# Vector engine: the last output combination of each unit is deferred into the following unit's step

A Trainium2 kernel in raw Bass, reviewed for correctness before it was run.

## The reference

~~~python
import numpy as np
import jax
import jax.numpy as jnp
def _softmax(x, axis=-1):
    return jax.nn.softmax(x, axis=axis)
def _gelu(x):
    return jax.nn.gelu(x, approximate=True)
def _silu(x):
    return jax.nn.silu(x)
def _sigmoid(x):
    return jax.nn.sigmoid(x)
def _layernorm(x, axis=-1, eps=1e-05):
    m = jnp.mean(x, axis=axis, keepdims=True)
    v = jnp.var(x, axis=axis, keepdims=True)
    return (x - m) / jnp.sqrt(v + eps)
def _scatter_add(tgt, idx, src, axis=0):
    return tgt.at[idx].add(src)
def _segment_sum(src, seg, n):
    return jax.ops.segment_sum(src, seg, n)
kernel_name = 'mk_conv_preact_d1_conv_nchw128_r4_14a504'
def setup_inputs(seed: int=0):
    np.random.seed(seed)
    _w = jnp.asarray
    def _rec_inputs():
        import jax
        import jax.numpy as jnp
        _gk = jax.random.key(seed)
        x = -0.0003957 + 1 * jax.random.normal(jax.random.fold_in(_gk, 1), (32, 32, 56, 56), jnp.float32)
        return x
    x = _rec_inputs()
    def _L0_conv_setup():
        import jax, jax.numpy as jnp
        import numpy as np
        DILATED_KS = (7, 7)
        SCALING = 1.0
        GROUPS = 1
        STRIDE = (1, 1)
        PADDING = (3, 3)
        def construct_kernel(weight, P):
            Hk, Wk = DILATED_KS
            lim_h, lim_w = (Hk // 2, Wk // 2)
            O, Cg, K = weight.shape
            ph = jnp.clip(P[0] * SCALING, -lim_h, lim_h) + lim_h
            pw = jnp.clip(P[1] * SCALING, -lim_w, lim_w) + lim_w
            ih = jnp.floor(ph).astype(jnp.int32)
            iw = jnp.floor(pw).astype(jnp.int32)
            rh = ph - ih
            rw = pw - iw
            cidx = jnp.broadcast_to(jnp.arange(Cg)[:, None], (Cg, K))
            kern = jnp.zeros((O, Cg, Hk, Wk), dtype=weight.dtype)
            corners = [(0, 0, (1 - rh) * (1 - rw)), (0, 1, (1 - rh) * rw), (1, 0, rh * (1 - rw)), (1, 1, rh * rw)]
            for di, dj, frac in corners:
                kern = kern.at[:, cidx, ih + di, iw + dj].add(weight * frac[None], mode='drop')
            return kern
        key = jax.random.key(seed)
        k1, k2, k3, k4 = jax.random.split(key, 4)
        x = jax.random.normal(k1, (32, 32, 56, 56), dtype=jnp.float32)
        weight = jax.random.normal(k2, (32, 32, 9), dtype=jnp.float32) * 0.05
        P = jax.random.normal(k3, (2, 32, 9), dtype=jnp.float32)
        bias = jax.random.normal(k4, (32,), dtype=jnp.float32) * 0.05
        return {'x': x, 'weight': weight, 'P': P, 'bias': bias}
    _L0_conv_all = _L0_conv_setup()
    _L0_conv_in = {k: v for k, v in _L0_conv_all.items() if k in ('weight', 'P', 'bias')}
    del _L0_conv_all
    return {'x': x, 'L0_conv_weight': _L0_conv_in['weight'], 'L0_conv_P': _L0_conv_in['P'], 'L0_conv_bias': _L0_conv_in['bias']}
def reference(x, L0_conv_weight, L0_conv_P, L0_conv_bias):
    import jax
    import jax.numpy as jnp
    def _L0_conv_ref(x, weight, P, bias):
        import jax, jax.numpy as jnp
        import numpy as np
        DILATED_KS = (7, 7)
        SCALING = 1.0
        GROUPS = 1
        STRIDE = (1, 1)
        PADDING = (3, 3)
        def construct_kernel(weight, P):
            Hk, Wk = DILATED_KS
            lim_h, lim_w = (Hk // 2, Wk // 2)
            O, Cg, K = weight.shape
            ph = jnp.clip(P[0] * SCALING, -lim_h, lim_h) + lim_h
            pw = jnp.clip(P[1] * SCALING, -lim_w, lim_w) + lim_w
            ih = jnp.floor(ph).astype(jnp.int32)
            iw = jnp.floor(pw).astype(jnp.int32)
            rh = ph - ih
            rw = pw - iw
            cidx = jnp.broadcast_to(jnp.arange(Cg)[:, None], (Cg, K))
            kern = jnp.zeros((O, Cg, Hk, Wk), dtype=weight.dtype)
            corners = [(0, 0, (1 - rh) * (1 - rw)), (0, 1, (1 - rh) * rw), (1, 0, rh * (1 - rw)), (1, 1, rh * rw)]
            for di, dj, frac in corners:
                kern = kern.at[:, cidx, ih + di, iw + dj].add(weight * frac[None], mode='drop')
            return kern
        kern = construct_kernel(weight, P)
        out = jax.lax.conv_general_dilated(x, kern, window_strides=STRIDE, padding=[(PADDING[0], PADDING[0]), (PADDING[1], PADDING[1])], dimension_numbers=('NCHW', 'OIHW', 'NCHW'), feature_group_count=GROUPS)
        return out + bias[None, :, None, None]
    def _gn(v, G=32, eps=1e-05):
        B_, C_, H_, W_ = v.shape
        g = v.reshape(B_, G, C_ // G, H_, W_)
        m = jnp.mean(g, axis=(2, 3, 4), keepdims=True)
        s = jnp.var(g, axis=(2, 3, 4), keepdims=True)
        return ((g - m) / jnp.sqrt(s + eps)).reshape(v.shape)
    def _ln_c(v, eps=1e-06):
        m = jnp.mean(v, axis=1, keepdims=True)
        s = jnp.var(v, axis=1, keepdims=True)
        return (v - m) / jnp.sqrt(s + eps)
    def _ln_t(v, eps=1e-05):
        m = jnp.mean(v, axis=-1, keepdims=True)
        s = jnp.var(v, axis=-1, keepdims=True)
        return (v - m) / jnp.sqrt(s + eps)
    def _to_tokens(v):
        B_, C_, H_, W_ = v.shape
        return v.reshape(B_, C_, H_ * W_).transpose(0, 2, 1)
    def _from_tokens(t, like):
        B_, C_, H_, W_ = like.shape
        return t.transpose(0, 2, 1).reshape(B_, C_, H_, W_)
    x = x + _L0_conv_ref(_gn(x), L0_conv_weight, L0_conv_P, L0_conv_bias)
    return x
_drawn_inputs = setup_inputs
def setup_inputs(seed=0):
    import zlib
    import numpy as np
    out = dict(_drawn_inputs(seed))
    spreads = {}
    factors = {}
    for name, (base, spread) in spreads.items():
        noise = np.random.default_rng([zlib.crc32(name.encode()), seed]).standard_normal(out[name].shape)
        drawn = base * np.exp(spread * noise) if base else spread * noise
        out[name] = jnp.asarray(drawn.astype(out[name].dtype))
    for name, factor in factors.items():
        out[name] = (out[name] * factor).astype(out[name].dtype)
    return out
~~~

## The kernel before

This version passed the check below.

~~~python
import concourse.bass as bass
from concourse import mybir
from contextlib import ExitStack
BATCH, CH, SIDE = 32, 32, 56
TAPS = 7
POINTS = 9
GROUPS = 4
ROWS = SIDE // GROUPS
PER = 2
UNITS = BATCH // PER
PLANE = ROWS * SIDE
PAD = TAPS // 2
WPAD = 64
QW = SIDE // 4
QS = QW + 1
N = PER * ROWS * QW
SLOTS = ROWS + 1
XLINES = PER * SLOTS
HALF = 64
X_SCALE = 256.0
W_SCALE = 2048.0
EPS = 1e-5
RING = 4
WINDOW = (2, 1, 0, 3)
STREAMS = [(1, 1), (1, 0), (1, 2), (0, 1), (0, 0), (0, 2), (2, 1), (2, 0), (2, 2)]
NS = len(STREAMS)
BATCHES = [(0, 1), (1, 2), (3, 1), (4, 2), (6, 1), (7, 2)]
THIRDS = 3
DIFFS = 4
NORMS = 2
OUTS = 7
NEWTON = 5
DMA = 16
LOAD = PER * GROUPS * DMA
SHIFTS = GROUPS * DMA
CHUNKS = 3
CP = CH * CHUNKS
def build(nc, x, weight, P, bias, out):
    fp32 = mybir.dt.float32
    fp16 = mybir.dt.float16
    i32 = mybir.dt.int32
    ALU = mybir.AluOpType
    ACT = mybir.ActivationFunctionType
    AX = mybir.AxisListType
    ctx = ExitStack()
    with ctx:
        def sb(name, shape, dt):
            return ctx.enter_context(nc.sbuf_tensor(name, shape, dt))
        def ps(name, shape):
            return ctx.enter_context(nc.psum_tensor(name, shape, fp32))
        def sem(name):
            return ctx.enter_context(nc.semaphore(name))
        xraw = sb("xraw", [128, RING * PER, PLANE], fp32)
        junk = sb("junk", [128, 2, PER, PLANE], fp16)
        moments = sb("moments", [128, 2 * PER], fp32)
        ssq = moments[:, 0:PER]
        xsum = moments[:, PER:2 * PER]
        negmean = sb("negmean", [128, PER], fp32)
        var = sb("var", [128, PER], fp32)
        rinv = sb("rinv", [128, PER], fp32)
        rtmp = sb("rtmp", [128, PER], fp32)
        scale = sb("scale", [128, PER], fp32)
        offset = sb("offset", [128, PER], fp32)
        xn = sb("xn", [128, 2, 2, XLINES, WPAD // 2], fp32)
        d = sb("d", [128, 2, XLINES, WPAD // 2], fp32)
        e = sb("e", [128, 3, 2, XLINES, QS], fp32)
        xs = sb("xs", [128, 2, NS, 2, SLOTS, QS, PER], fp16)
        xb = sb("xb", [128, 2, NS, 2, SLOTS, QS, PER], fp16)
        m11 = sb("m11", [128, N], fp32)
        eo = sb("eo", [128, N, 2], fp32)
        part = sb("part", [128, 2, N, 2], fp32)
        result = sb("result", [128, 2, PER * PLANE], fp32)
        wnat = sb("wnat", [CH, CH * POINTS], fp32)
        pts = sb("pts", [CP, 2, CHUNKS], fp32)
        offs = sb("offs", [CP, 24], fp32)
        hat = sb("hat", [CP, CHUNKS, 24], fp32)
        ident = sb("ident", [CH, CH], fp32)
        eye = sb("eye", [128, 128], fp32)
        fold = sb("fold", [128, 128], fp32)
        own = sb("own", [CP, CH], fp32)
        diag = sb("diag", [CP, CHUNKS, 16, CH], fp32)
        cols = sb("cols", [CP, CHUNKS, 8, CH], fp32)
        kern = sb("kern", [128, 4, 2, 2, HALF], fp32)
        sums4 = sb("sums4", [128, 5, 2, 2, HALF], fp32)
        w = sb("w", [128, 2, NS, 2, 2, HALF], fp16)
        wmax = sb("wmax", [CH, 1], fp32)
        srow = sb("srow", [1, 5], fp32)
        scales = sb("scales", [128, 3], fp32)
        biascol = sb("biascol", [128, 1], fp32)
        ones = sb("ones", [1, 128], fp32)
        unused = sb("unused", [1, 1], fp32)
        zeros = sb("zeros", [128, 512], fp16)
        ps_eo = ps("ps_eo", [128, 2, 512])
        ps_x = ps("ps_x", [128, 2, 512])
        ps_y = ps("ps_y", [128, 2, 512])
        ps_s = ps("ps_s", [128, 512])
        ps_stat = ps("ps_stat", [128, 512])
        var_ps = ps_stat[:, 0:PER]
        mean_ps = ps_stat[:, PER:2 * PER]
        x_loaded = [sem(f"x_loaded_{r}") for r in range(RING)]
        stored = [sem("stored_even"), sem("stored_odd")]
        weights_loaded = sem("weights_loaded")
        points_loaded = sem("points_loaded")
        bias_loaded = sem("bias_loaded")
        shifted = [[sem(f"shifted_{'even' if par == 0 else 'odd'}_{b}") for b in range(THIRDS)] for par in range(2)]
        sum_ready = sem("sum_ready")
        negmean_ready = sem("negmean_ready")
        ssq_ready = sem("ssq_ready")
        folded = sem("folded")
        var_ready = sem("var_ready")
        rinv_ready = sem("rinv_ready")
        newton = sem("newton")
        normalised = sem("normalised")
        last_group_normalised = sem("last_group_normalised")
        differenced = sem("differenced")
        hi_ready = sem("hi_ready")
        lo_ready = sem("lo_ready")
        conv_done = sem("conv_done")
        m11_ready = sem("m11_ready")
        seeded = sem("seeded")
        combined = sem("combined")
        eye_built = sem("eye_built")
        own_built = sem("own_built")
        fold_built = sem("fold_built")
        offs_built = sem("offs_built")
        ones_built = sem("ones_built")
        ident_built = sem("ident_built")
        zeros_built = sem("zeros_built")
        xn_zeroed = sem("xn_zeroed")
        ends_zeroed = sem("ends_zeroed")
        edges_zeroed = sem("edges_zeroed")
        hats = sem("hats")
        diag_ready = sem("diag_ready")
        cols_ready = sem("cols_ready")
        weights_turned = sem("weights_turned")
        wmax_ready = sem("wmax_ready")
        wmax_row = sem("wmax_row")
        srow_step = sem("srow_step")
        scales_in_psum = sem("scales_in_psum")
        scales_ready = sem("scales_ready")
        kern_in_psum = sem("kern_in_psum")
        kern_ready = sem("kern_ready")
        filt_summed = sem("filt_summed")
        whi_ready = sem("whi_ready")
        wlo_ready = sem("wlo_ready")
        marked = sem("marked")
        block = ctx.enter_context(nc.Block())
        def image(r, m):
            return xraw[:, r * PER + m, :]
        def dram_rows(t, u, m, g):
            return t[bass.ds(u * PER + m, 1), :, GROUPS - 1 - g::GROUPS, :].rearrange("m c n w -> (m c) n w")
        def fetch(queue, u, r, m, g):
            queue.dma_start(image(r, m)[32 * g:32 * g + 32, :].rearrange("c (n w) -> c n w", w=SIDE),
                            dram_rows(x, u, m, g)).then_inc(x_loaded[r], DMA)
        def mean_fold(u):
            return 2 * u + 1
        def var_fold(u):
            return 2 * u + 2
        def put(queue, u, par, m, g):
            queue.dma_start(dram_rows(out, u, m, g),
                            result[32 * g:32 * g + 32, par, PLANE * m:PLANE * (m + 1)].rearrange(
                                "c (n w) -> c n w", w=SIDE)).then_inc(stored[par], DMA)
        def last_store(queue, first):
            queue.wait_ge(combined, OUTS * UNITS)
            for m in range(PER):
                for g in (first, first + 2):
                    put(queue, UNITS - 1, (UNITS - 1) % 2, m, g)
        def width(s):
            return QS - 1 if STREAMS[s] in ((1, 1), (1, 2), (2, 1), (2, 2)) else QS
        def stream(s, par, count):
            i, j = STREAMS[s]
            if j != 1:
                return e[:, i].rearrange("p s (m n) q -> p s m (n q)", m=PER)
            src = xn[:, par, 0] if i == 1 else d[:, i // 2]
            return src[:, :, 1:2 * width(s):2].rearrange("p (m n) q -> p m n q", m=PER)
        def halves(par, n, s, count):
            if count == 1:
                return xs[:, par, s, n, :, 0:width(s)].rearrange("p n q m -> p m n q")
            return xs[:, par, s:s + count, n].rearrange("p s n q m -> p s m (n q)")
        def both(ap, step):
            return bass.AP(tensor=ap.tensor, offset=ap.offset, ap=[ap.ap[0], [step, 2], *ap.ap[1:]])
        def bank(s):
            if s in (0, 3):
                return ps_s[:, 0:N]
            if s == 6:
                return ps_eo[:, 1, 0:N]
            return {1: ps_eo, 4: ps_x, 7: ps_y}[s - (s % 3 == 2)][:, (s % 3) - 1, 0:N]
        def pair_of(t):
            return t[:, :, 0:N].rearrange("p k n -> p n k")
        def two_phases(flat, k):
            return flat.rearrange("p (n k) -> p n k", k=4)[:, :, k::2]
        SUMS = [((1, 2), 0, 1), ((3, 4), 3, 3)]
        PURE = [(0, 4), (1, 7)]
        def filters(n):
            if n == 0:
                return sums4[:, 4:5], slice(0, 1)
            if n == 1:
                return sums4[:, 0:2], slice(1, 3)
            if n == 2:
                return kern[:, 0::2], slice(4, 6)
            if n == 3:
                return sums4[:, 2:4], slice(3, 7, 3)
            return kern[:, 1::2], slice(7, 9)
        FILTER_STEPS = 5
        FILTER_OF = (1, 2, 2, 4, 3, 3, 4, 5, 5)
        def flat(ap):
            return ap.rearrange("p s a b c -> p s (a b c)")
        @block.sync
        def _(sp):
            def load(u, r, groups=range(GROUPS)):
                for m in range(PER):
                    for g in groups:
                        fetch(sp, u, r, m, g)
            def store(u, par):
                sp.wait_ge(combined, OUTS * u + OUTS)
                for m in range(PER):
                    for g in range(GROUPS):
                        put(sp, u, par, m, g)
            load(0, 0, (0, 1))
            load(1, 1)
            sp.dma_start(biascol[:, :], bias.rearrange("(a c b) -> a c b", a=1, b=1)
                         .broadcast_to([GROUPS, CH, 1])).then_inc(bias_loaded, DMA)
            load(2, 2)
            load(3, 3)
            with sp.Fori(0, UNITS // RING - 1) as it:
                for h in range(RING):
                    u = it * RING + h
                    sp.wait_ge(seeded, 2 * u + 2)
                    sp.wait_ge(last_group_normalised, NORMS * u + NORMS)
                    load(u + RING, h)
                    store(u, h % 2)
            for u in range(UNITS - RING, UNITS - 1):
                store(u, u % 2)
            last_store(sp, 0)
            for par in range(2):
                sp.wait_ge(stored[par], LOAD * (UNITS // 2))
        @block.scalar
        def _(act):
            for m in range(PER):
                for g in (2, 3):
                    fetch(act, 0, 0, m, g)
            act.wait_ge(ones_built, 1)
            act.activation(unused[:, :], ones[:, 0:1], ACT.Abs_reciprocal_sqrt)
            def sums(u, r, nth):
                act.wait_ge(x_loaded[r], LOAD * (nth + 1))
                if not isinstance(u, int) or u > 0:
                    act.wait_ge(folded, mean_fold(u - 1))
                for m in range(PER):
                    last = act.activation(junk[:, r % 2, m, :], image(r, m), ACT.Identity, accum_out=xsum[:, m:m + 1])
                last.then_inc(sum_ready, 1)
            def squares(u, r):
                act.wait_ge(negmean_ready, u + 1)
                if not isinstance(u, int) or u > 0:
                    act.wait_ge(folded, var_fold(u - 1))
                for m in range(PER):
                    last = act.activation(junk[:, r % 2, m, :], image(r, m), ACT.Square, bias=negmean[:, m:m + 1],
                                          accum_out=ssq[:, m:m + 1])
                last.then_inc(ssq_ready, 1)
            def root(u):
                act.wait_ge(var_ready, u + 1)
                act.activation(rinv[:, :], var[:, :], ACT.Abs_reciprocal_sqrt).then_inc(rinv_ready, 1)
            def normalise(u, r, first=False):
                act.wait_ge(newton, NEWTON * (u + 1))
                if not first:
                    act.wait_ge(differenced, DIFFS * (u - 1))
                    act.wait_ge(hi_ready, NS * (u - 1))
                    act.wait_ge(lo_ready, NS * (u - 1))
                for m in range(PER):
                    act.activation(xn[0:96, r % 2, :, SLOTS * m + 1:SLOTS * m + 1 + ROWS, 1:1 + SIDE // 2],
                                   image(r, m)[0:96, :].rearrange("p (n w k) -> p k n w", n=ROWS, k=2),
                                   ACT.Identity, bias=offset[0:96, m:m + 1],
                                   scale=scale[0:96, m:m + 1]).then_inc(normalised, 1)
            def high(u, par, s, count, first=False):
                if s == 0:
                    act.wait_ge(normalised, NORMS * (u + 1))
                    act.wait_ge(last_group_normalised, NORMS * (u + 1))
                else:
                    act.wait_ge(differenced, DIFFS * u + {1: 1, 3: 2, 4: 3, 6: 2, 7: 4}[s])
                if not first:
                    act.wait_ge(conv_done, NS * (u - 2) + s + count)
                act.activation(halves(par, 0, s, count), stream(s, par, count), ACT.Copy).then_inc(hi_ready, count)
            def middle(u, first=False):
                act.wait_ge(conv_done, NS * u + 1)
                if not first:
                    act.wait_ge(combined, OUTS * (u - 1) + 1)
                act.activation(m11[:, :], bank(0), ACT.Identity, bias=biascol[:, 0:1],
                               scale=scales[:, 1:2]).then_inc(m11_ready, 1)
            def seed(u, r, k, first=False):
                if first:
                    act.wait_ge(marked, k + 1)
                else:
                    act.wait_ge(combined, OUTS * (u - 1) + (4, 7)[k])
                photo = xraw[:, PER * r:PER * (r + 1), :].rearrange("p m (n k) -> p m n k", k=4)[:, :, :, k::2]
                act.activation(pair_of((ps_x, ps_y)[k]).rearrange("p (n m) k -> p m n k", m=PER), photo,
                               ACT.Copy, scale=scales[:, 2:3]).then_inc(seeded, 1)
            def step(u, h, nth, nxt, stats, early, first=False, second=False):
                a = 1 - h % 2
                if nxt:
                    high(u + 1, a, *BATCHES[0], first=first)
                    high(u + 1, a, *BATCHES[1], first=first)
                middle(u, first)
                seed(u, h, 0, first)
                if stats:
                    squares(u + 2, (h + 2) % RING)
                if nxt:
                    for batch in BATCHES[2:]:
                        high(u + 1, a, *batch, first=first)
                seed(u, h, 1, first)
                if stats:
                    root(u + 2)
                if early:
                    sums(u + 3, (h + 3) % RING, nth)
                if stats:
                    normalise(u + 2, (h + 2) % RING)
            sums(0, 0, 0)
            squares(0, 0)
            root(0)
            act.wait_ge(xn_zeroed, 6)
            normalise(0, 0, first=True)
            def filter_high(n):
                act.wait_ge(filt_summed, (3, 1, 0, 2, 0)[n])
                act.wait_ge(kern_ready, 2)
                src, dst = filters(n)
                act.activation(flat(w[:, 0, dst]), flat(src), ACT.Copy).then_inc(whi_ready, 1)
            act.wait_ge(edges_zeroed, 2)
            high(0, 0, *BATCHES[0], first=True)
            filter_high(0)
            filter_high(1)
            high(0, 0, *BATCHES[1], first=True)
            sums(1, 1, 0)
            filter_high(2)
            filter_high(3)
            filter_high(4)
            for batch in BATCHES[2:]:
                high(0, 0, *batch, first=True)
            squares(1, 1)
            root(1)
            sums(2, 2, 0)
            normalise(1, 1, first=True)
            act.wait_ge(bias_loaded, DMA)
            for h in range(RING):
                step(h, h, (h + 3) // RING, True, True, True, first=h == 0)
            with act.Fori(1, UNITS // RING - 1) as it:
                for h in range(RING):
                    step(it * RING + h, h, it + (h + 3) // RING, True, True, True)
            for h in range(RING):
                u = UNITS - RING + h
                step(u, h, (u + 3) // RING, u + 1 < UNITS, u + 2 < UNITS, u + 3 < UNITS)
            last_store(act, 1)
        @block.vector
        def _(dve):
            def mean(u):
                dve.wait_ge(folded, mean_fold(u))
                dve.wait_ge(newton, NEWTON * u)
                dve.tensor_copy(negmean[:, :], mean_ps).then_inc(negmean_ready, 1)
            def spread(u):
                dve.wait_ge(folded, var_fold(u))
                dve.wait_ge(newton, NEWTON * u)
                dve.tensor_scalar(var[:, :], var_ps, -1.0, EPS, ALU.mult, ALU.add).then_inc(var_ready, 1)
            def less(o, x0, shift, x1):
                dve.tensor_tensor(o, both(x0, shift), both(x1, 0), ALU.subtract).then_inc(differenced, 1)
            def odd_differences(u, par):
                dve.wait_ge(normalised, NORMS * (u + 1))
                dve.wait_ge(last_group_normalised, NORMS * (u + 1))
                less(e[:, 1], xn[:, par, 0, :, 0:2 * QS:2], 2, xn[:, par, 0, :, 1:2 * QS:2])
            def differences(u, par):
                half = 2 * QS + 1
                dve.wait_ge(normalised, NORMS * (u + 1))
                dve.wait_ge(last_group_normalised, NORMS * (u + 1))
                even = xn[:, par, 1, :, 0:half]
                before = bass.AP(tensor=even.tensor, offset=even.offset - 1, ap=even.ap)
                less(d[:, :, :, 0:half], before, 1, xn[:, par, 0, :, 0:half])
            def second_differences(u, i):
                dve.wait_ge(differenced, DIFFS * u + 2)
                less(e[:, i], d[:, i // 2, :, 0:2 * QS:2], 2, d[:, i // 2, :, 1:2 * QS:2])
            def low(u, par, s, count):
                dve.wait_ge(hi_ready, NS * u + s + count)
                dve.tensor_tensor(halves(par, 1, s, count), stream(s, par, count), halves(par, 0, s, count),
                                  ALU.subtract).then_inc(lo_ready, count)
            def add(o, psum, x):
                dve.scalar_tensor_tensor(o, psum, scales[:, 1:2], x, ALU.mult, ALU.add).then_inc(combined, 1)
            def twice(ap):
                return ap.unsqueeze(2).broadcast_to([128, N, 2])
            def outs_0(u):
                dve.wait_ge(conv_done, NS * u + 3)
                dve.wait_ge(m11_ready, u + 1)
                add(eo[:, :, :], pair_of(ps_eo), twice(m11[:, :]))
            def outs_1(u):
                dve.wait_ge(conv_done, NS * u + 4)
                dve.wait_ge(combined, OUTS * u + 1)
                add(part[:, 0], twice(bank(3)), eo[:, :, :])
            def outs_2(u, par, nth):
                dve.wait_ge(conv_done, NS * u + 6)
                dve.wait_ge(combined, OUTS * u + 2)
                dve.wait_ge(stored[par], LOAD * nth)
                for m in range(PER):
                    add(two_phases(result[:, par, PLANE * m:PLANE * (m + 1)], 0), pair_of(ps_x)[:, m::PER],
                        part[:, 0, m::PER])
            def outs_3(u):
                dve.wait_ge(conv_done, NS * u + 7)
                dve.wait_ge(combined, OUTS * u + 1)
                add(part[:, 1], twice(bank(6)), eo[:, :, :])
            def outs_4(u, par):
                dve.wait_ge(conv_done, NS * u + 9)
                dve.wait_ge(combined, OUTS * u + 5)
                for m in range(PER):
                    add(two_phases(result[:, par, PLANE * m:PLANE * (m + 1)], 1), pair_of(ps_y)[:, m::PER],
                        part[:, 1, m::PER])
            def step(u, h, nth, nxt, stats):
                a = 1 - h
                if nxt:
                    odd_differences(u + 1, a)
                    differences(u + 1, a)
                if stats:
                    mean(u + 2)
                if nxt:
                    low(u + 1, a, *BATCHES[0])
                    low(u + 1, a, *BATCHES[1])
                    second_differences(u + 1, 0)
                    second_differences(u + 1, 2)
                outs_0(u)
                if nxt:
                    low(u + 1, a, *BATCHES[2])
                outs_1(u)
                if stats:
                    spread(u + 2)
                if nxt:
                    low(u + 1, a, *BATCHES[3])
                if nxt:
                    low(u + 1, a, *BATCHES[4])
                outs_2(u, h, nth)
                if nxt:
                    low(u + 1, a, *BATCHES[5])
                outs_3(u)
                outs_4(u, h)
            dve.memset(zeros[:, :], 0.0).then_inc(zeros_built, 1)
            for n in range(16):
                g, r, t = n % 4, n // 4 % 2, n // 8
                dve.memset(offs[:, n:n + 1], -float(4 * t + WINDOW[g] - 1 + r)).then_inc(offs_built, 1)
            dve.memset(ones[:, :], 1.0).then_inc(ones_built, 1)
            dve.memset(xn[:, :, :, :, 0:1], 0.0).then_inc(xn_zeroed, 1)
            dve.memset(xn[:, :, :, :, 1 + SIDE // 2:WPAD // 2], 0.0).then_inc(xn_zeroed, 1)
            for par in range(2):
                dve.memset(xn[:, par, :, ::SLOTS, 1:1 + SIDE // 2], 0.0).then_inc(xn_zeroed, 1)
                dve.memset(xn[96:128, par, :, ROWS::SLOTS, 1:1 + SIDE // 2], 0.0).then_inc(xn_zeroed, 1)
            dve.wait_ge(points_loaded, 2 * DMA)
            dve.tensor_scalar(pts[:, :, :], pts[:, :, :], -float(PAD), float(PAD), ALU.max, ALU.min).then_inc(hats, 1)
            dve.wait_ge(hats, 1)
            dve.wait_ge(offs_built, 16 + 8)
            for a, b, t in ((0, 16, 0), (16, 24, 1)):
                dve.scalar_tensor_tensor(hat[:, :, a:b], pts[:, t, :].unsqueeze(2).broadcast_to([CP, CHUNKS, b - a]),
                                         float(PAD), offs[:, a:b].unsqueeze(1).broadcast_to([CP, CHUNKS, b - a]),
                                         ALU.add, ALU.add).then_inc(hats, 1)
            dve.wait_ge(hats, 3)
            dve.scalar_tensor_tensor(hat[:, :, :], hat[:, :, :], -1.0, hat[:, :, :], ALU.mult, ALU.min
                                     ).then_inc(hats, 1)
            dve.wait_ge(hats, 4)
            dve.tensor_scalar(hat[:, :, :], hat[:, :, :], 1.0, 0.0, ALU.add, ALU.max).then_inc(hats, 1)
            dve.wait_ge(weights_loaded, DMA)
            dve.tensor_reduce(wmax[:, :], wnat[:, :], AX.X, ALU.max, apply_absolute_value=True
                              ).then_inc(wmax_ready, 1)
            dve.wait_ge(hats, 5)
            dve.wait_ge(own_built, 1 + CHUNKS)
            dve.wait_ge(weights_turned, 1)
            for k in range(CHUNKS):
                dve.tensor_tensor(diag[:, k], hat[:, k, 0:16].unsqueeze(2).broadcast_to([CP, 16, CH]),
                                  own[:, :].unsqueeze(1).broadcast_to([CP, 16, CH]), ALU.mult
                                  ).then_inc(diag_ready, 1)
                dve.tensor_tensor(cols[:, k], ps_s[0:CP, CH * k:CH * k + CH].unsqueeze(1).broadcast_to([CP, 8, CH]),
                                  hat[:, k, 16:24].unsqueeze(2).broadcast_to([CP, 8, CH]), ALU.mult
                                  ).then_inc(cols_ready, 1)
            mean(0)
            dve.wait_ge(wmax_row, 1)
            dve.tensor_reduce(srow[:, 0:1], ps_stat[0:1, 8:8 + CH], AX.X, ALU.max).then_inc(srow_step, 1)
            dve.wait_ge(srow_step, 1)
            dve.tensor_scalar(srow[:, 1:2], srow[:, 0:1], 2.0 ** -60, None, ALU.max).then_inc(srow_step, 1)
            dve.wait_ge(srow_step, 2)
            dve.tensor_scalar(srow[:, 0:1].bitcast(i32), srow[:, 1:2].bitcast(i32), 0x7F800000, None,
                              ALU.bitwise_and).then_inc(srow_step, 1)
            dve.wait_ge(srow_step, 3)
            dve.reciprocal(srow[:, 1:2], srow[:, 0:1]).then_inc(srow_step, 1)
            dve.wait_ge(srow_step, 4)
            dve.tensor_scalar(srow[:, 2:3], srow[:, 1:2], W_SCALE, None, ALU.mult).then_inc(srow_step, 1)
            dve.tensor_scalar(srow[:, 3:4], srow[:, 0:1], 1.0 / (W_SCALE * X_SCALE), None,
                              ALU.mult).then_inc(srow_step, 1)
            dve.tensor_scalar(srow[:, 4:5], srow[:, 1:2], W_SCALE * X_SCALE, None, ALU.mult).then_inc(srow_step, 1)
            dve.wait_ge(scales_in_psum, 1)
            dve.tensor_copy(scales[:, :], ps_s[:, 128:131]).then_inc(scales_ready, 1)
            dve.wait_ge(scales_ready, 1)
            spread(0)
            for t, pair in enumerate((ps_eo, ps_x)):
                dve.wait_ge(kern_in_psum, 2 * t + 2)
                dve.tensor_scalar(kern[:, :, :, t, :].rearrange("p j q (r o) -> p r (j q) o", r=2),
                                  pair[:, :, 0:256].rearrange("p r (v o) -> p r v o", o=CH),
                                  scales[:, 0:1], None, ALU.mult).then_inc(kern_ready, 1)
            def filter_sum(n, o, a, b):
                dve.tensor_tensor(flat(o), flat(a), flat(b), ALU.add).then_inc(filt_summed, 1)
            def filter_low(n):
                dve.wait_ge(whi_ready, n + 1)
                src, dst = filters(n)
                dve.tensor_tensor(flat(w[:, 1, dst]), flat(src), flat(w[:, 0, dst]), ALU.subtract
                                  ).then_inc(wlo_ready, 1)
            dve.wait_ge(kern_ready, 2)
            filter_sum(0, sums4[:, 0:2], kern[:, 0::2], kern[:, 1::2])
            filter_sum(1, sums4[:, 2:4], kern[:, 0:2], kern[:, 2:4])
            dve.wait_ge(filt_summed, 1)
            filter_sum(2, sums4[:, 4:5], sums4[:, 0:1], sums4[:, 1:2])
            odd_differences(0, 0)
            differences(0, 0)
            low(0, 0, *BATCHES[0])
            filter_low(0)
            low(0, 0, *BATCHES[1])
            filter_low(1)
            second_differences(0, 0)
            second_differences(0, 2)
            mean(1)
            for batch in BATCHES[2:4]:
                low(0, 0, *batch)
            for n in (2, 3, 4):
                filter_low(n)
            for batch in BATCHES[4:]:
                low(0, 0, *batch)
            spread(1)
            for u in range(2):
                step(u, u, 0, True, True)
            with dve.Fori(1, UNITS // 2 - 2) as it:
                for h in range(2):
                    step(it * 2 + h, h, it, True, True)
            for h in range(4):
                u = UNITS - 4 + h
                step(u, u % 2, u // 2, u + 1 < UNITS, u + 2 < UNITS)
        @block.gpsimd
        def _(pool):
            for t in range(2):
                pool.dma_start(pts[:, t, :], P[t:t + 1].rearrange("t c (a k) -> (t c a) k", a=CHUNKS)
                               ).then_inc(points_loaded, DMA)
            pool.dma_start(wnat[:, :], weight.rearrange("o c k -> o (c k)")).then_inc(weights_loaded, DMA)
            pool.memset(ident[:, :], 0.0).then_inc(ident_built, 1)
            pool.wait_ge(ident_built, 1)
            pool.affine_select(out=ident[:, :], in_=ident[:, :], compare_op=ALU.not_equal, fill=1.0,
                               base=0, pattern=[[-1, CH]], channel_multiplier=1).then_inc(ident_built, 1)
            for n in range(8):
                j, q = n // 2, n % 2
                pool.memset(offs[:, 16 + n:17 + n], -float(4 * q + j)).then_inc(offs_built, 1)
            pool.memset(own[:, :], 0.0).then_inc(own_built, 1)
            for n in range(CHUNKS):
                pool.wait_ge(own_built, n + 1)
                pool.affine_select(out=own[:, :], in_=own[:, :], compare_op=ALU.not_equal, fill=1.0,
                                   base=-n, pattern=[[-CHUNKS, CH]], channel_multiplier=1).then_inc(own_built, 1)
            pool.memset(eye[:, :], 0.0).then_inc(eye_built, 1)
            for n, k in enumerate(range(1 - GROUPS, GROUPS)):
                pool.wait_ge(eye_built, n + 1)
                pool.affine_select(out=eye[:, :], in_=eye[:, :], compare_op=ALU.not_equal, fill=1.0,
                                   base=32 * k, pattern=[[-1, 128]], channel_multiplier=1).then_inc(eye_built, 1)
            pool.wait_ge(eye_built, 2 * GROUPS)
            pool.tensor_scalar(fold[:, :], eye[:, :], -1.0 / (SIDE * SIDE), None, ALU.mult).then_inc(fold_built, 1)
            for par in range(2):
                pool.memset(xs[:, par, 0::6, :, :, QS - 1, :].rearrange("p s a n m -> p s (a n) m"), 0.0
                            ).then_inc(edges_zeroed, 1)
            for b in range(THIRDS):
                pool.memset(xb[:, :, 3 * b + 2, 1, SLOTS - 1], 0.0).then_inc(ends_zeroed, 1)
            def shift(u, par, b):
                pool.wait_ge(hi_ready, NS * u + 3 * b + 3)
                pool.wait_ge(lo_ready, NS * u + 3 * b + 3)
                line = QS * PER
                run = 3 * 2 * SLOTS * line
                src = xs[:, par, 3 * b:3 * b + 3].rearrange("p s a n q m -> p (s a n q m)")
                dst = xb[:, par, 3 * b:3 * b + 3].rearrange("p s a n q m -> p (s a n q m)")
                for g in (0, 2, 1, 3):
                    past, k = divmod(WINDOW[g] + 2, GROUPS)
                    f = WINDOW.index(k)
                    pool.dma_start(dst[32 * g:32 * g + 32, 0:run - line * past],
                                   src[32 * f:32 * f + 32, line * past:run]).then_inc(shifted[par][b], DMA)
            def newton_step(u):
                k = NEWTON * u
                pool.wait_ge(rinv_ready, u + 1)
                pool.tensor_tensor(rtmp[:, :], rinv[:, :], rinv[:, :], ALU.mult).then_inc(newton, 1)
                pool.wait_ge(newton, k + 1)
                pool.tensor_tensor(rtmp[:, :], rtmp[:, :], var[:, :], ALU.mult).then_inc(newton, 1)
                pool.wait_ge(newton, k + 2)
                pool.tensor_scalar(rtmp[:, :], rtmp[:, :], -0.5 * X_SCALE, 1.5 * X_SCALE,
                                   ALU.mult, ALU.add).then_inc(newton, 1)
                pool.wait_ge(newton, k + 3)
                if u:
                    pool.wait_ge(normalised, NORMS * u)
                    pool.wait_ge(last_group_normalised, NORMS * u)
                pool.tensor_tensor(scale[:, :], rtmp[:, :], rinv[:, :], ALU.mult).then_inc(newton, 1)
                pool.wait_ge(newton, k + 4)
                pool.wait_ge(negmean_ready, u + 1)
                pool.tensor_tensor(offset[:, :], scale[:, :], negmean[:, :], ALU.mult).then_inc(newton, 1)
            def normalise(u):
                newton_step(u)
                pool.wait_ge(newton, NEWTON * (u + 1))
                if u > 1:
                    pool.wait_ge(differenced, DIFFS * (u - 1))
                    pool.wait_ge(hi_ready, NS * (u - 1))
                    pool.wait_ge(lo_ready, NS * (u - 1))
                for m in range(PER):
                    pool.tensor_scalar(xn[96:128, u % 2, :, SLOTS * m:SLOTS * m + ROWS, 1:1 + SIDE // 2],
                                       image(u % RING, m)[96:128, :].rearrange("p (n w k) -> p k n w", n=ROWS, k=2),
                                       scale[96:128, m:m + 1], offset[96:128, m:m + 1], ALU.mult, ALU.add
                                       ).then_inc(last_group_normalised, 1)
            pool.wait_ge(ends_zeroed, THIRDS)
            pool.wait_ge(xn_zeroed, 6)
            normalise(0)
            for u in range(UNITS):
                shift(u, u % 2, 0)
                if u == 0:
                    shift(u, u % 2, 1)
                if u + 1 < UNITS:
                    normalise(u + 1)
                if u:
                    shift(u, u % 2, 1)
                shift(u, u % 2, 2)
        @block.tensor
        def _(pe):
            pe.wait_ge(zeros_built, 1)
            for n in range(8):
                last = pe.matmul(ps_y[:, n % 2, 0:N], zeros[:, 0:128], zeros[:, 0:N], start=True, stop=True)
            last.then_inc(marked, 1)
            pe.wait_ge(weights_loaded, DMA)
            pe.wait_ge(ident_built, 2)
            by_point = wnat[:, :].rearrange("o (p k) -> o k p", k=CHUNKS)
            for k in range(CHUNKS):
                last = pe.matmul(ps_s[0:CP, CH * k:CH * k + CH], by_point[:, k], ident[:, :], start=True, stop=True)
            last.then_inc(weights_turned, 1)
            pe.wait_ge(wmax_ready, 1)
            pe.matmul(ps_stat[0:1, 8:8 + CH], wmax[:, :], ident[:, :], start=True, stop=True).then_inc(wmax_row, 1)
            def fold_columns(a, b):
                for p in (0, HALF):
                    last = pe.matmul(ps_stat[p:p + HALF, a:b], fold[:, p:p + HALF], moments[:, a:b],
                                     start=True, stop=True)
                last.then_inc(folded, 1)
            def mean(u):
                pe.wait_ge(sum_ready, u + 1)
                pe.wait_ge(negmean_ready, u)
                fold_columns(PER, 2 * PER)
            def variance(u):
                pe.wait_ge(ssq_ready, u + 1)
                pe.wait_ge(var_ready, u)
                fold_columns(0, PER)
            pe.wait_ge(ones_built, 1)
            for k in range(CHUNKS):
                pe.wait_ge(diag_ready, k + 1)
                pe.wait_ge(cols_ready, k + 1)
                if k == CHUNKS - 1:
                    pe.wait_ge(fold_built, 1)
                    pe.wait_ge(wmax_ready, 1)
                    mean(0)
                for n in range(4):
                    last = pe.matmul((ps_eo, ps_x)[n // 2][:, n % 2, 0:256],
                                     diag[:, k, 4 * n:4 * n + 4, :].rearrange("p g c -> p (g c)"),
                                     cols[:, k].rearrange("p v o -> p (v o)"), start=k == 0, stop=k == CHUNKS - 1)
                    if k == CHUNKS - 1:
                        last.then_inc(kern_in_psum, 1)
            pe.wait_ge(srow_step, 7)
            pe.matmul(ps_s[:, 128:131], ones[:, :], srow[:, 2:5], start=True, stop=True).then_inc(scales_in_psum, 1)
            variance(0)
            pe.wait_ge(kern_ready, 2)
            pe.wait_ge(scales_ready, 1)
            for k in range(2):
                last = pe.matmul(ps_x[:, k, 0:N], zeros[:, 0:128], zeros[:, 0:N], start=True, stop=True)
            last.then_inc(marked, 1)
            mean(1)
            variance(1)
            def convolve(u, par, s, nth):
                i, j = STREAMS[s]
                pe.wait_ge(whi_ready, FILTER_OF[s])
                pe.wait_ge(lo_ready, NS * u + s + 1)
                into = bank(s).rearrange("p (n q) -> p n q", n=ROWS)
                order = [(n, q, t) for n in range(3) for q in range(2 if s < NS - 1 else 1) for t in range(2)]
                fresh = s not in (4, 5, 7, 8)
                for c, (n, q, t) in enumerate(order):
                    if n == 2 and order[c - 1][0] == 1:
                        pe.wait_ge(wlo_ready, FILTER_OF[s])
                    wide = min(QW, width(s) - q)
                    for p, xs_or_xb in ((HALF, xs), (0, xb)):
                        if c == 0 and p == 0 and s % 3 == 0:
                            pe.wait_ge(shifted[par][s // 3], SHIFTS * (nth + 1))
                        moving = xs_or_xb[:, par, s, n % 2, t:t + ROWS, q:q + wide, :]
                        last = pe.matmul(into[p:p + HALF, :, 0:PER * wide], w[:, n // 2, s, q, t, :],
                                         moving.rearrange("p n q m -> p n (q m)"),
                                         start=fresh and c == 0, stop=c == len(order) - 1,
                                         skip_group_check=not fresh)
                last.then_inc(conv_done, 1)
            def step(u, par, nth, stats, first=False):
                for s in range(NS):
                    if s == 0 and not first:
                        pe.wait_ge(combined, OUTS * (u - 1) + 2)
                    if s == 2 and not first:
                        pe.wait_ge(combined, OUTS * (u - 1) + 5)
                    if s == 3:
                        pe.wait_ge(m11_ready, u + 1)
                    if s == 1 and stats:
                        mean(u + 2)
                    if s == 5 and stats:
                        variance(u + 2)
                    if s == 4:
                        pe.wait_ge(seeded, 2 * u + 1)
                    if s == 6:
                        pe.wait_ge(combined, OUTS * u + 1)
                    if s == 7:
                        pe.wait_ge(seeded, 2 * u + 2)
                    convolve(u, par, s, nth)
            for u in range(2):
                step(u, u, 0, True, first=u == 0)
            with pe.Fori(1, UNITS // 2 - 2) as it:
                for h in range(2):
                    step(it * 2 + h, h, it, True)
            for h in range(4):
                u = UNITS - 4 + h
                step(u, u % 2, u // 2, u + 2 < UNITS)
def kernel(**inputs):
    import numpy as np
    import concourse.bacc as bacc
    from concourse.bass_utils import run_bass_kernel_spmd
    nc = bacc.Bacc("TRN2", target_bir_lowering=False, num_devices=1)
    arrays, args = {}, []
    for name in ("x", "L0_conv_weight", "L0_conv_P", "L0_conv_bias"):
        a = np.ascontiguousarray(inputs[name])
        arrays[name] = a
        args.append(nc.dram_tensor(name, a.shape, mybir.dt.from_np(a.dtype), kind="ExternalInput").ap())
    args.append(nc.dram_tensor("out", (BATCH, CH, SIDE, SIDE), mybir.dt.float32, kind="ExternalOutput").ap())
    build(nc, *args)
    r = run_bass_kernel_spmd(nc, [arrays], core_ids=[0])
    return r.results[0]["out"]
~~~

## The change

The Vector engine's final combination of a unit, `outs_4`, waits for that unit's ninth convolution stream, so at the end of a step it stalls the engine until the Tensor engine has finished. The change moves `outs_4(u - 1, a)` into the next step, behind `odd_differences(u + 1, a)` and `differences(u + 1, a)`. ScalarE and the convolution then receive the next unit's differences earlier. Unit 0 has no predecessor and skips the call, and the last unit's combination is issued once after all steps.

~~~diff
--- before.py
+++ after.py
@@ -410,8 +410,10 @@
                 a = 1 - h
                 if nxt:
                     odd_differences(u + 1, a)
                     differences(u + 1, a)
+                if not isinstance(u, int) or u:
+                    outs_4(u - 1, a)
                 if stats:
                     mean(u + 2)
                 if nxt:
                     low(u + 1, a, *BATCHES[0])
@@ -431,9 +433,8 @@
                 outs_2(u, h, nth)
                 if nxt:
                     low(u + 1, a, *BATCHES[5])
                 outs_3(u)
-                outs_4(u, h)
             dve.memset(zeros[:, :], 0.0).then_inc(zeros_built, 1)
             for n in range(16):
                 g, r, t = n % 4, n // 4 % 2, n // 8
                 dve.memset(offs[:, n:n + 1], -float(4 * t + WINDOW[g] - 1 + r)).then_inc(offs_built, 1)
@@ -528,8 +529,9 @@
                     step(it * 2 + h, h, it, True, True)
             for h in range(4):
                 u = UNITS - 4 + h
                 step(u, u % 2, u // 2, u + 1 < UNITS, u + 2 < UNITS)
+            outs_4(UNITS - 1, 1)
         @block.gpsimd
         def _(pool):
             for t in range(2):
                 pool.dma_start(pts[:, t, :], P[t:t + 1].rearrange("t c (a k) -> (t c a) k", a=CHUNKS)
~~~

## The check

The check is the build for the chip, then a run in the instruction-level simulator with its race detector on. The run must end, and the outputs must be finite and agree with the reference within bounds. The ways it can end:

A. it passes
B. a data race: two accesses to the same memory (SBUF, PSUM or DRAM) that nothing orders, a PSUM bank conflict among them
C. a semaphore race: a wait that different increments can meet, or an increment or clear that is not ordered with a wait and can change what the wait sees
D. deadlock or hang: instructions wait on each other for ever, whether the build finds the cycle, the simulator stops, or the run times out
E. NaN or inf turns up in an output or on the way
F. wrong values: finite, but they differ from the reference by more than the check allows
G. a read of memory that was never written or still holds another tile's data, or an access out of bounds
H. the build refuses the kernel: no space, an operand or instruction that the hardware rules do not allow, or a check of the builder such as low-precision accumulation
I. the chip stops the program with an error

## The review, before the run

In effect `outs_4(u-1)` swaps places with `odd_differences(u+1)` and `differences(u+1)`. All other Vector work keeps its order.

**Counts.**
- `combined` per unit is 1, 1, 2, 1, 2. `outs_4(u-1)` still precedes `outs_0(u)`, so each value from 7u+1 to 7u+7 keeps its meaning.
- Step 0 skips the call, steps 1 to 15 serve units 0 to 14, and the tail serves unit 15. The total is 112, which `last_store` needs.
- `Fori(1, 6)` covers units 2 to 11, where `u` is not an int, so the guard is true. The boundary calls are `outs_4(1, 1)` and `outs_4(11, 1)`.
- Parity: `a = 1 - h` is the parity of u-1. The tail passes 1 for unit 15.
- Loop expressions such as `OUTS * (u - 1) + 5` have the form ScalarE and TensorE already use.

**Deadlock.** The differences must not depend on `outs_4(u-1)`.
- They need both normalisations of unit u+1. ScalarE's is at the end of its step u-1. Its waits there include `seed(u-1, 1)` on `outs_4(u-2)`, and `sums(u+2)` on a load queued behind `store(u-3)`. Both combinations come earlier on the Vector engine.
- GpSimd's follows `shift(u, 0)`, which needs `lo_ready` 9u+3. Vector step u-1 supplies it.
- `outs_4(u-1)` needs `conv_done` 9u. Stream 7 of u-1 needs `seed(u-1, 1)`, hence `outs_4(u-2)`, one step earlier.
- `store(0)` now waits into Vector step 1, but `load(4, 0)` is issued before it. `load(5)` waits for that store and is needed only in ScalarE step 2.

**PSUM.**
- `ps_y` is read later. `seed(u, 1)` rewrites it only after `combined` 7(u-1)+7, and streams 7 and 8 wait for `seeded` 2u+2.
- `ps_eo` bank 1 is guarded by 7(u-1)+5, which still means `outs_3`.
- `ps_s` is guarded by 7(u-1)+2 and `m11_ready`. `ps_stat` ordering is untouched.

**SBUF.**
- `part[:, 1]`: `outs_3(u)` waits for 7u+1, past `outs_4(u-1)`.
- `eo`: `outs_0(u)` still follows `outs_4(u-1)`, whose wait proves `outs_3(u-1)` finished.
- `result`: `outs_2` waits for the old store. The new store waits for 7u+7, after `outs_4(u)`.
- `xs` and `xb`: `high` waits on `conv_done` explicitly, and `low` and `shift` follow through `hi_ready`. Nobody relied on `differenced` implying a finished convolution.
- `xn`: both writers wait explicitly on `differenced`, `hi_ready` and `lo_ready`.

**Least trusted place: `d`, reused by the Vector engine itself.** `low(u+1, 6)` reads `d[:, 1]`, and `differences(u+2)` overwrites it.
- Before, `outs_4(u)` stood between them, and its wait on 7u+5 proved that earlier Vector work had finished. That wait now comes after the overwrite.
- The read of `d[:, 0]` by stream 3 stays covered through `spread(u+2)`, `root`, Newton and `normalise`. `e[:, 1]` is covered through `shift(u+1, 0)`, which waits for `lo_ready` 9(u+1)+3.
- Stream 6's `low` comes after `spread`, and no wait before `differences(u+2)` reaches it. Only the Vector queue's program order remains.
- This is write-after-read on one in-order engine, with two `outs_2` adds, another `low`, `outs_3` and `odd_differences` between. The Trainium skill's VectorE page records stale same-engine read-after-write. An earlier read should not see a later write.
- ScalarE's reads of `d` are closed by the `hi_ready` waits in `low`. A detector demanding a semaphore even for this pair would report it, which is the main risk.

**Same-engine read-after-write.** `outs_4` keeps its wait on `outs_3`. `second_differences` keeps its wait on `differenced`.

**Build and numerics.** There are no new buffers, shapes or dtypes. The arithmetic and its order per element are unchanged, and every output is still written.

Chances: A 0.70, B 0.20, C 0.02, D 0.03, E 0.01, F 0.02, G 0.01, H 0.01, I 0.00.

Forecast: A

## The result

The version failed with a data race.

~~~text
RaceCondition: Single-core race (core 0)
WRITE(d) without proper synchronization with prior op READ(d) which is DVE instruction #81, but this WRITE is only synchronized with DVE instructions through #79.
Prior Instruction I-1385 : DVE TensorTensor wait:S[hi_ready]>=16 out=[dt.float16@xs_set+13950:[[16200, 128], [1, 2], [30, 15], [2, 14]]] in=[dt.float32@d_set+961:[[1920, 128], [32, 30], [2, 14]], dt.float16@xs_set+13500:[[16200, 128], [1, 2], [30, 15], [2, 14]]] op=AluOpType.subtract  update:S[lo_ready]++1
Current Instruction I-1401 : DVE TensorTensor wait:S[last_group_normalised]>=6 out=[dt.float32@d_set:[[1920, 128], [32, 60], [1, 31]]] in=[dt.float32@xn_set+959:[[3840, 128], [1, 2], [32, 30], [1, 31]], dt.float32@xn_set:[[3840, 128], [0, 2], [32, 30], [1, 31]]] op=AluOpType.subtract  update:S[differenced]++1
~~~

## The repair

A later version passed the same check. Against the failing version:

~~~diff
--- before.py
+++ after.py
@@ -367,6 +367,8 @@
                 half = 2 * QS + 1
                 dve.wait_ge(normalised, NORMS * (u + 1))
                 dve.wait_ge(last_group_normalised, NORMS * (u + 1))
+                if not isinstance(u, int) or u:
+                    dve.wait_ge(lo_ready, NS * u)
                 even = xn[:, par, 1, :, 0:half]
                 before = bass.AP(tensor=even.tensor, offset=even.offset - 1, ap=even.ap)
                 less(d[:, :, :, 0:half], before, 1, xn[:, par, 0, :, 0:half])
~~~

## Why

**The pair in the message.** The prior instruction waits for `hi_ready` 16 and reads `d_set+961`.
- `low` waits for `NS * u + s + count`. With u = 1, s = 6 and count = 1 this is 9 + 6 + 1 = 16, so the instruction is `low(1, 1, 6, 1)`, issued in Vector step 0 from `BATCHES[4]`.
- Stream 6 is `(2, 1)`, so `stream` reads `d[:, 1]`, which begins at 30 × 32 = 960. The slice starts one element further on.
- The current instruction waits for `last_group_normalised` 6 = `NORMS * (u + 1)` with u = 2. It is `differences(2, 0)`, issued in Vector step 1, and it overwrites both halves of `d`.

**What ordered the pair before the change.** `outs_4(0, ...)` stood at the end of step 0 and waited for `combined` at `OUTS * u + 5` = 5.
- That count is reached by `outs_3(0)`: one each from `outs_0` and `outs_1`, two from `outs_2`, one from `outs_3`.
- `outs_3(0)` comes after `low(1, 1, 6, 1)` in the queue. The wait therefore covered the read, and `differences(2, 0)` followed it.

**What the change did.** In step 1 the order is now `odd_differences(2)`, `differences(2)`, then `outs_4(0)`. The wait comes after the overwrite.

Between the read and the overwrite, the waits of `outs_2`, of `low` for `BATCHES[5]` and of `outs_3` reach no further than `outs_1(0)`. What else remains are the two normalisation waits.
- They lead back through `newton`, `rinv_ready` and `root(2)` to `var_ready`, hence to `spread(2)` in Vector step 0.
- `spread(2)` is followed in the code by `low` of `BATCHES[3]` and then `low` of `BATCHES[4]`. If numbers follow issue order, `spread(2)` is #79 and the read is #81, which agrees with "only synchronized with DVE instructions through #79".
- The other chains stop earlier. `normalise(2)` waits for `lo_ready` 9, which is unit 0 only. `shift(1, 1, 0)` waits for `lo_ready` 12, which is streams 0 to 2 of unit 1.

So only the Vector queue's program order separates the read from the write, and the detector does not accept that.

**Why not one trip earlier.** `differences(1)` overwrites what `low(0, 0, 6, 1)` read. In the prologue `spread(1)` comes after all `low` batches of unit 0, so the chain through `var_ready` covers that read. In `step`, `spread(u + 2)` sits before `BATCHES[3]`, and the cover ends too soon.

**The repair.** The added wait is `dve.wait_ge(lo_ready, NS * u)` in `differences`.
- For u = 2 it requires `lo_ready` 18. The counts in `BATCHES` sum to 9 per unit, so 18 means every `low` of unit 1 has finished, #81 among them.
- All those increments come earlier in the same queue, so the wait cannot block for ever.
- The guard line skips unit 0, where nothing has been read yet.

The wait is the cure, the guard only leaves out a wait for a count of 0, and the deferral of `outs_4` stays. The diff contains nothing else and that version passed, so no second fault of the change is left that the check sees. The wait is a true semaphore order on the reported read, not a way around the detector.

The runs do not show whether any value was ever wrong. The detector reports the missing order, not a corrupted result.

## On a chip

Harm on a chip is not shown, and it looks unlikely: this is a write after a read on one in-order engine with several Vector instructions between. The Trainium skill's page "VectorE: DVE Perf Modes" measures stale data between two instructions for a same-engine read after write and reports that one intervening op removes it. It gives no measurement of a write overtaking an earlier instruction's read, so the judgement is an inference.

## The review in hindsight

The review named the exact pair and the mechanism: `low(u+1, 6)` reads `d[:, 1]`, `differences(u+2)` overwrites it, and the wait in `outs_4` that used to stand between them now comes later. It also found that coverage ends at `spread`, which the message's "through #79" bears out. It then forecast A, with 0.20 for B.

The step that went wrong is resting the forecast on "This is write-after-read on one in-order engine" together with "An earlier read should not see a later write." That argues about the hardware, while the check asks whether something orders the two accesses. The review named a detector that demands a semaphore even for this pair as the main risk, yet without support rated it the less likely case.

The review's own sentence, "Only the Vector queue's program order remains", was the evidence for B. Every other same-engine reuse it examined, such as stream 3's read of `d[:, 0]`, `e[:, 1]`, `eo` and `part[:, 1]`, was closed by a semaphore chain. The code itself waits on the Vector engine's own counters, as in `dve.wait_ge(combined, OUTS * u + 1)`, there for a read after a write. This pair was the one exception, newly made by the change.

## What to carry to other kernels

When an instruction is moved within one engine's queue, list the waits that move with it and ask which later buffer reuses those waits were ordering, including reuses unrelated to the instruction itself. This race detector reported a write after a read on the same engine when no semaphore chain reached the read; program order alone did not satisfy it. For each such pair, trace every wait in front of the write back to the last instruction it proves finished and compare that with the position of the read. Where all of them fall short, one remedy to check is a wait on the counter that the reading instructions already increment, at a count that cannot be reached before the read has finished.
